# A change to a kernel

A Trainium2 kernel in Tile for eight cores. Each change is traced through the code before it is run; then its result is given, and at the end why.

## The inputs

From the reference program:

~~~python
kernel_name = 'mk_flamingo_gated_d1_seqx_r2_437b8b'
~~~

The reference program's inputs, by name, type and shape, before any split over the cores:

~~~text
x: bfloat16 [8, 1024, 512]
ctx_768: bfloat16 [8, 1024, 384]
g_xattn: bfloat16 [1]
g_ffn: bfloat16 [1]
L0_xattn_Wq: bfloat16 [512, 512]
L0_xattn_Wk: bfloat16 [384, 512]
L0_xattn_Wv: bfloat16 [384, 512]
L0_xattn_Wo: bfloat16 [512, 512]
L0_xattn_bo: bfloat16 [512]
L0_ffn_Wq: bfloat16 [512, 512]
L0_ffn_bq: bfloat16 [512]
L0_ffn_Wk: bfloat16 [512, 512]
L0_ffn_bk: bfloat16 [512]
L0_ffn_Wv: bfloat16 [512, 512]
L0_ffn_bv: bfloat16 [512]
L0_ffn_Wp: bfloat16 [512, 512]
L0_ffn_bp: bfloat16 [512]
L0_ffn_Wr: bfloat16 [15, 512]
L0_ffn_br: bfloat16 [15]
L0_ffn_Ws: bfloat16 [2, 512]
L0_ffn_bs: bfloat16 [2]
L0_ffn_temperature: bfloat16 [16, 1, 1]
L0_ffn_query_embedding: bfloat16 [16, 1, 32]
~~~

## The kernel

This version passes the check below. Parts that the changes do not touch are left out, as marked.

~~~python
from concourse import bass, mybir
from concourse.masks import make_identity
BF = mybir.dt.bfloat16
F32 = mybir.dt.float32
I32 = mybir.dt.int32
AF = mybir.ActivationFunctionType
ALU = mybir.AluOpType
AX = mybir.AxisListType
GROUPS = [list(range(8))]
LN_EPS = 1e-5
F_SHIFT = -28.0
R_LO = 1e-30
# ... lines 13 to 16 left out
def exact_path(tc, ins, out):
    nc = tc.nc
    V, S, T, G, SP = nc.vector, nc.scalar, nc.tensor, nc.gpsimd, nc.sync
    gd = nc.dram_tensor("gath_exact", [8, 128, 4096], BF)
    def bcast(ap, p=128):
        return ap.unsqueeze(0).to_broadcast([p] + list(ap.shape))
    with tc.sbuf_pool(name="ec", bufs=1) as ec, tc.sbuf_pool(name="ew", bufs=2) as ew, \
            tc.psum_pool(name="es", bufs=2) as es, tc.psum_pool(name="et", bufs=1) as et, \
            tc.psum_pool(name="em", bufs=2) as em:
        def load(nm, shape, src, tag=None):
# ... lines 27 to 33 left out
        x_sb = load("e_x", [128, 8, 512], ins["x"][0].rearrange("(t p) d -> p t d", p=128))
        c_sb = load("e_c", [128, 8, 384], ins["ctx_768"][0].rearrange("(t p) d -> p t d", p=128))
        ident = ec.tile([128, 128], BF, name="e_id")
        make_identity(nc, ident[:])
        nhalf = ec.tile([128, 16], F32, name="e_nh")
        V.memset(nhalf[:], -0.5)
        g2 = ec.tile([128, 2], BF, name="e_g2")
        SP.dma_start(out=g2[:, 0:1], in_=bcast(ins["g_xattn"][:]))
        SP.dma_start(out=g2[:, 1:2], in_=bcast(ins["g_ffn"][:]))
# ... lines 43 to 54 left out
        def tpose(dst, srcs, p=128):
# ... lines 56 to 62 left out
        def norm_T(dst, src):
            for t in range(8):
                st = ew.tile([128, 6], F32, name="e_st")
                mv = ew.tile([128, 2], F32, name="e_mv")
                V.bn_stats(st[:], src[:, t, :])
                V.bn_aggr(mv[:], st[:])
                rs = ew.tile([128, 1], F32, name="e_rs")
                G.tensor_scalar(rs[:], mv[:, 1:2], 1.0, LN_EPS, op0=ALU.mult, op1=ALU.add)
                G.tensor_tensor(rs[:], rs[:], nhalf[:, 0:1], op=ALU.pow)
                xn = ew.tile([128, 512], BF, name="e_xn")
# ... lines 73 to 88 left out
        def attend(dst, qT, kT, v, nh, hd, scale):
            for t in range(8):
                for h in range(nh):
                    r0, ct = (h * hd) % 128, (h * hd) // 128
# ... lines 93 to 106 left out
                    for k in range(8):
                        T.matmul(o[:, 0:hd], pT[:, k, :], v[:, k, h * hd:(h + 1) * hd], start=k == 0, stop=k == 7)
                    V.tensor_scalar(dst[:, t, h * hd:(h + 1) * hd], o[:, 0:hd], sm[:], None, op0=ALU.mult)
        cT = ec.tile([128, 3, 1024], BF, name="e_cT")
        xT = ec.tile([128, 4, 1024], BF, name="e_xT")
        qT = ec.tile([128, 4, 1024], BF, name="e_qT")
        kT = ec.tile([128, 4, 1024], BF, name="e_kT")
        v = ec.tile([128, 8, 512], BF, name="e_v")
        o = ec.tile([128, 8, 512], BF, name="e_o")
        x2 = ec.tile([128, 8, 512], F32, name="e_x2")
        rows_T(cT, c_sb, 3)
        norm_T(xT, x_sb)
        cols(qT, load_w("L0_xattn_Wq", 4), 4, xT)
        cols(kT, load_w("L0_xattn_Wk", 3), 3, cT)
        rows(cT, load_w("L0_xattn_Wv", 3), 3, lambda t, p: V.tensor_copy(v[:, t, :], p[:]))
        attend(o, qT, kT, v, 8, 64, 64 ** -0.5)
        rows_T(xT, o, 4)
        bo = load_b("L0_xattn_bo", ins["L0_xattn_bo"][:], 512)
        def add_x(t, p):
            V.tensor_tensor(x2[:, t, :], p[:], bo[:], op=ALU.add)
            V.scalar_tensor_tensor(x2[:, t, :], x2[:, t, :], tg[:, 0:1], x_sb[:, t, :], op0=ALU.mult, op1=ALU.add)
        rows(xT, load_w("L0_xattn_Wo", 4), 4, add_x)
        norm_T(xT, x2)
        def load_wT(nm):
            w = load_w(nm, 4)
            wT = ec.tile([128, 4, 512], BF, name="e_wT", tag="wT")
            for it in range(4):
                tpose(wT[:, it, :].rearrange("p (a o) -> p a o", a=4), [w[:, a, it * 128:(it + 1) * 128] for a in range(4)])
            return wT
        bias = {n: load_b(f"L0_ffn_{n}", ins[f"L0_ffn_{n}"][:], 512) for n in ("bq", "bk", "bv", "bp")}
        qe = load_b("L0_ffn_query_embedding", ins["L0_ffn_query_embedding"][:, 0, :].flatten(), 512)
        def heads(ap):
            return ap.rearrange("p (h d) -> p h d", d=32)
        def q_row(t, p):
            q = ew.tile([128, 512], F32, name="e_q")
            V.tensor_tensor(q[:], p[:], bias["bq"][:], op=ALU.add)
            sq = ew.tile([128, 512], F32, name="e_sq")
            V.tensor_tensor(sq[:], q[:], q[:], op=ALU.mult)
            n = ew.tile([128, 16], F32, name="e_n")
            V.tensor_reduce(n[:], heads(sq[:]), axis=AX.X, op=ALU.add)
            G.tensor_tensor(n[:], n[:], nhalf[:], op=ALU.pow)
            V.tensor_tensor(heads(q[:]), heads(q[:]), n[:].unsqueeze(2).to_broadcast([128, 16, 32]), op=ALU.mult)
            V.tensor_tensor(o[:, t, :], q[:], qe[:], op=ALU.add)
        rows(xT, load_wT("L0_ffn_Wq"), 4, q_row)
        rows_T(qT, o, 4)
        def k_row(t, p):
            q = ew.tile([128, 512], F32, name="e_q")
            V.tensor_tensor(q[:], p[:], bias["bk"][:], op=ALU.add)
            V.tensor_tensor(heads(o[:, t, :]), heads(q[:]), sp[:].unsqueeze(2).to_broadcast([128, 16, 32]), op=ALU.mult)
        rows(xT, load_wT("L0_ffn_Wk"), 4, k_row)
        rows_T(kT, o, 4)
        rows(xT, load_wT("L0_ffn_Wv"), 4, lambda t, p: V.tensor_tensor(v[:, t, :], p[:], bias["bv"][:], op=ALU.add))
        attend(o, qT, kT, v, 16, 32, 1.0)
        rows_T(xT, o, 4)
        wrs = ec.tile([17, 512], BF, name="e_wrs")
        SP.dma_start(out=wrs[0:15, :], in_=ins["L0_ffn_Wr"][:, :])
        SP.dma_start(out=wrs[15:17, :], in_=ins["L0_ffn_Ws"][:, :])
        brs = ec.tile([128, 17], BF, name="e_brs")
        SP.dma_start(out=brs[:, 0:15], in_=bcast(ins["L0_ffn_br"][:]))
        SP.dma_start(out=brs[:, 15:17], in_=bcast(ins["L0_ffn_bs"][:]))
# ... lines 167 to 169 left out
        def gate(t, p):
# ... lines 171 to 177 left out
            V.tensor_scalar(e[:, 0:15], l[:, 0:15], m8[:, 0:1], None, op0=ALU.subtract)
            V.tensor_scalar(e[:, 15:18], m8[:, 0:3], m8[:, 0:1], None, op0=ALU.subtract)
            V.tensor_scalar(e[:, 18:20], l[:, 15:17], m2[:], None, op0=ALU.subtract)
            S.activation(e[:], e[:], AF.Exp)
# ... lines 182 to 185 left out
            V.reciprocal(sm[:, 0:2], sm[:, 0:2])
# ... lines 187 to 194 left out
        for t in range(8):
            p = em.tile([128, 512], F32, name="e_pj")
            for i in range(4):
                T.matmul(p[:, 0:17], xT[:, i, t * 128:(t + 1) * 128], wrsT[:, i, :], start=i == 0, stop=i == 3)
            gate(t, p)
        def fin(t, p):
            q = ew.tile([128, 512], F32, name="e_q")
            V.scalar_tensor_tensor(q[:], p[:], g[:, t:t + 1], bias["bp"][:], op0=ALU.mult, op1=ALU.add)
            V.scalar_tensor_tensor(o[:, t, :], q[:], tg[:, 1:2], x2[:, t, :], op0=ALU.mult, op1=ALU.add)
        rows(xT, load_wT("L0_ffn_Wp"), 4, fin)
        with tc.collective(replica_groups=GROUPS, shared_outs=[gd[:, :, :]], sems=1) as cc:
            (recv,) = cc.sems
            inc = cc.remote_dma_broadcast_einops(gd[:, :, :], o[:].rearrange("p t c -> p (t c)"),
                                                 remote_sem=recv, repeat="R p f -> S R p f")
            cc.wait_inc(recv, inc, acquire=[gd[:, :, :]])
        for r in range(8):
            SP.dma_start(out=out[r, :, :].rearrange("(t p) d -> p t d", p=128),
                         in_=gd[r, :, :].rearrange("p (t d) -> p t d", d=512))
# ... lines 213 to 229 stand in the diff
    c_d = ins["ctx_768"][0]
    from contextlib import ExitStack
    with ExitStack() as es:
        cst = es.enter_context(tc.sbuf_pool(name="cst", bufs=1))
# ... lines 234 to 241 stand in the diff
            turn[kind] += 1
# ... lines 243 to 259 stand in the diff
        wT = [cst.tile([128, 4, 512], BF, name=f"wT{i}") for i in range(4)]
        wrsT = cst.tile([128, 4, 17], BF, name="wrsT")
        wrs = cst.tile([17, 512], BF, name="wrs")
        ident = cst.tile([128, 128], BF, name="ident")
        ones = cst.tile([128, 128], BF, name="ones")
        bo_b = cst.tile([128, 512], BF, name="bo_b")
        bq_b = cst.tile([128, 512], BF, name="bq_b")
        bv_b = cst.tile([128, 512], BF, name="bv_b")
        bp_b = cst.tile([128, 512], BF, name="bp_b")
        qe_b = cst.tile([128, 512], BF, name="qe_b")
# ... lines 270 to 278 stand in the diff
        tg = cst.tile([128, 2], F32, name="tg")
        nhalf = cst.tile([128, 4], F32, name="nhalf")
        rr = cst.tile([128, 192], F32, name="rr")
        rx = rr[:, 0:64].rearrange("p (c a q h) -> p c a q h", c=4, a=4, q=2)
        rf = rr[:, 64:192].rearrange("p (c a q h) -> p c a q h", c=4, a=4, q=2)
        def bcast(ap, p=128):
# ... lines 285 to 315 stand in the diff
        SP.dma_start(out=wrs[0:15, :], in_=ins["L0_ffn_Wr"][:, :])
# ... lines 317 to 322 stand in the diff
        G.memset(vx[:, :, :, 64:65], 1.0)
        G.memset(vf[:, :, :, 32:33], 1.0)
        def transpose4(dst, srcs, eng=None):
            n = len(srcs)
            p = bank("mm", [128, 4, 128], BF)
            for i, s in enumerate(srcs):
                T.transpose(p[:, i, :], s, ident[:])
            if eng is S:
                S.copy(dst, p[:, 0:n, :])
# ... lines 332 to 376 stand in the diff
        def wrs_transpose():
            p = bank("mm", [128, 4, 18], BF)
            for i in range(4):
                T.transpose(p[:, i, 0:17], wrs[:, i * 128:(i + 1) * 128], ident[0:17, 0:17])
            V.tensor_copy(wrsT[:], p[:, :, 0:17])
# ... lines 382 to 387 stand in the diff
                for j in range(2):
                    kt = 2 * kp + k
                    T.matmul(s[:, j, k, :], kT[64 * j:64 * j + 64, pr, kt * 128:(kt + 1) * 128],
                             qT[64 * j:64 * j + 64, pr, c * 256:(c + 1) * 256],
                             start=True, stop=True, skip_group_check=True)
            p = pp.tile([128, 2, 2, 256], BF, name="p")
            S.activation(p[:], s[:], AF.Exp, scale=64 ** -0.5)
            P[("x", c, pr, kp)] = p
# ... lines 396 to 402 stand in the diff
            for k in range(2):
                for j in range(2):
                    for q in range(2):
                        T.matmul(a[:, q, j, :], p[:, j, k, q * 128:(q + 1) * 128], vx[:, 2 * kp + k, 2 * pr + j, 0:65],
                                 start=kp == 0 and k == 0 and j == 0 and q == 0, stop=kp == 3 and k == 1,
                                 skip_group_check=True)
            if kp == 3:
                r = rx[:, c, pr]
# ... lines 411 to 436 stand in the diff
                    for q in range(2):
                        T.matmul(a[:, q, 2 * u + j, :], p[:, j, k, q * 128:(q + 1) * 128],
                                 vf[:, 2 * kp + k, 4 * Q + 2 * u + j, 0:33],
# ... lines 440 to 459 stand in the diff
            transpose4(oT[t][:], [o[:, t % 2, i * 128:(i + 1) * 128] for i in range(4)])
        def xp2(t):
            p = bank("mm", [128, 512], F32)
            o = oT.pop(t)
# ... lines 464 to 475 stand in the diff
                ct = 2 * cp + j
                for i in range(4):
                    T.matmul(p[:, j, :], wT[0][:, i, ct * 128:(ct + 1) * 128], late["ynT"][:, i, c * 256:(c + 1) * 256],
                             start=i == 0, stop=i == 3, skip_group_check=True)
            for j in range(2):
                ct = 2 * cp + j
                V.tensor_scalar(fkT[:, ct, c * 256:(c + 1) * 256], p[:, j, :], bk_f[:, ct:ct + 1], spk[:, ct:ct + 1],
                                op0=ALU.add, op1=ALU.mult)
        def f_v(t):
            p = bank("mm", [128, 512], F32)
            for i in range(4):
                T.matmul(p[:], late["ynT"][:, i, t * 128:(t + 1) * 128], wT[1][:, i, :], start=i == 0, stop=i == 3)
            V.tensor_tensor(vf[:, t, :, 0:32], p[:].rearrange("p (h d) -> p h d", d=32),
                            bv_b[:].rearrange("p (h d) -> p h d", d=32), op=ALU.add)
        qrow = {}
# ... lines 491 to 504 stand in the diff
            y = wk.tile([128, 32], F32, name="qy")
            u = wk.tile([128, 32], F32, name="qu")
            h = wk.tile([128, 32], F32, name="qh")
            V.tensor_scalar(u[:].bitcast(I32), a[:].bitcast(I32), 1, None, op0=ALU.logical_shift_right)
            V.tensor_scalar(y[:].bitcast(I32), u[:].bitcast(I32), -1.0, float(0x5F3759DF), op0=ALU.mult, op1=ALU.add)
            V.tensor_scalar(h[:], a[:], -0.5, None, op0=ALU.mult)
            for _ in range(3):
                V.tensor_tensor(u[:], y[:], y[:], op=ALU.mult)
# ... lines 513 to 519 stand in the diff
                G.tensor_tensor(qb[:], m[:], qe_b[:], op=ALU.add)
                qrow[(c, i)] = qb
        def f_q3(t):
            qb = qrow.pop((t // 2, t % 2))
            if t == 0:
                late["fqT"] = cst.tile([128, 4, 1024], BF, name="fqT", tag="A")
            transpose4(late["fqT"][:, :, t * 128:(t + 1) * 128], [qb[:, k * 128:(k + 1) * 128] for k in range(4)])
        hT = {}
        def fp0(c, Q):
            if Q == 0:
                hT[c] = wk.tile([128, 2, 4, 128], BF, name="hT")
            p = bank("mm", [128, 4, 128], BF)
            for i in range(2):
                T.transpose(p[:, i, :], osb[("f", c)][:, i, Q * 128:(Q + 1) * 128], ident[:])
            V.tensor_copy(hT[c][:, :, Q, :], p[:, 0:2, :])
        gt = {}
        def fp1(c):
            lg = bank("mm", [128, 2, 17], F32)
            for i in range(2):
                for k in range(4):
                    T.matmul(lg[:, i, :], hT[c][:, i, k, :], wrsT[:, k, :], start=i == 0 and k == 0, stop=k == 3,
                             skip_group_check=True)
            n = 2
            ls = wk.tile([128, n, 17], F32, name="ls")
            V.tensor_tensor(ls[:], lg[:], brs_b[:].unsqueeze(1).to_broadcast([128, n, 17]), op=ALU.add)
            e = wk.tile([128, n, 20], F32, name="e")
            m8 = wk.tile([128, n, 8], F32, name="m8")
            m2 = wk.tile([128, n], F32, name="m2")
            for i in range(n):
                V.max(m8[:, i, :], ls[:, i, 0:15])
            V.tensor_tensor(m2[:], ls[:, :, 15], ls[:, :, 16], op=ALU.max)
            V.tensor_tensor(e[:, :, 0:15], ls[:, :, 0:15], m8[:, :, 0:1].to_broadcast([128, n, 15]), op=ALU.subtract)
# ... lines 552 to 561 stand in the diff
            V.tensor_reduce(sm[:, :, 2], e[:, :, 15:18], axis=AX.X, op=ALU.add)
            rc = wk.tile([128, n, 2], F32, name="rc")
            V.reciprocal(rc[:], sm[:, :, 0:2])
            sw = wk.tile([128, n, 2], F32, name="sw")
            V.tensor_tensor(sw[:], e[:, :, 18:20], rc[:, :, 1:2].to_broadcast([128, n, 2]), op=ALU.mult)
            g = wk.tile([128, n], F32, name="g")
            gs = wk.tile([128, n], F32, name="gs")
# ... lines 569 to 572 left out
            V.tensor_tensor(g[:], g[:], gs[:], op=ALU.add)
            V.tensor_scalar(g[:], g[:], 2.0, tg[:, 1:2], op0=ALU.mult, op1=ALU.mult)
            gt[c] = g
            gt[("res", c)] = wk.tile([128, 2, 512], BF, name="res")
        def fp3(c, i):
            p = bank("mm", [128, 512], F32)
            for k in range(4):
# ... lines 580 to 600 stand in the diff
        flag = fl.tile([128, 1], I32, name="flag")
        flags = fl.tile([128, 8, 1], I32, name="flags")
        fsum = fl.tile([128, 1], I32, name="fsum")
        def in_range(lo, hi, k):
            V.tensor_scalar(okm[:, lo:hi], rr[:, lo:hi], R_LO, None, op0=ALU.is_ge)
            V.scalar_tensor_tensor(okm[:, lo:hi], rr[:, lo:hi], R_HI, okm[:, lo:hi], op0=ALU.is_le, op1=ALU.mult)
            V.tensor_reduce(cnt[:, k:k + 1], okm[:, lo:hi], axis=AX.X, op=ALU.add)
        def share_flag():
            V.tensor_tensor(cntb[:], cnt[:, 0:1], cnt[:, 1:2], op=ALU.add)
            p = bank("mm", [128, 1], F32)
            T.matmul(p[:], ones[:], cntb[:], start=True, stop=True)
            V.tensor_scalar(flag[:], p[:], float(128 * 192) - 0.5, None, op0=ALU.is_lt)
            with tc.collective(replica_groups=GROUPS, shared_outs=[flags[:]], sems=1) as cc:
                (recv,) = cc.sems
                inc = cc.remote_dma_broadcast_einops(flags[:], flag[:], remote_sem=recv, repeat="R p f -> S p R f")
# ... lines 616 to 627 stand in the diff
            V.tensor_scalar(tg[:], tg[:], -2.0, 1.0, op0=ALU.mult, op1=ALU.add)
# ... lines 629 to 753 stand in the diff
~~~

## The check

Each version is built for the chip and then run in the instruction-level simulator with its race detector on. The run must end, and the outputs must be finite and agree with the reference within bounds. A version can fail by a data race, a semaphore race, a deadlock, NaN or inf, wrong values, a read of memory that it has not written, or a refusal by the build. The simulator fills memory that was never written with NaN and refuses most reads of bytes that still belong to an earlier tile. Tile gives a tile its slot at its first write; tiles of one tag take their slots in the order in which the code first writes them, while other ready work may be reordered; a deadlock over slots is found when the kernel is built.

## Change 1, to the kernel above

~~~diff
--- before.py
+++ after.py
@@ -213,17 +213,11 @@
 def kernel(tc, ins, outs):
     nc = tc.nc
     out = outs[0]
-    V, S, T, G, SP = nc.vector, nc.scalar, nc.tensor, nc.gpsimd, nc.sync
-    x_d = ins["x"][0]
-    c_d = ins["ctx_768"][0]
-    sizes = [2, 2, 2, 1, 1]
-    gath = [nc.dram_tensor(f"gath{i}", [8, 128, 512 * n], BF) for i, n in enumerate(sizes)]
-    from contextlib import ExitStack
     with tc.sbuf_pool(name="fl", bufs=1) as fl:
-        bad = main_path(tc, ins, out, gath, fl)
+        bad = main_path(tc, ins, out, fl)
     with tc.If(bad != 0):
         exact_path(tc, ins, out)
-def main_path(tc, ins, out, gath, fl):
+def main_path(tc, ins, out, fl):
     nc = tc.nc
     V, S, T, G, SP = nc.vector, nc.scalar, nc.tensor, nc.gpsimd, nc.sync
     x_d = ins["x"][0]
@@ -234,8 +228,8 @@
         wk = es.enter_context(tc.sbuf_pool(name="wk", bufs=2))
         pp = es.enter_context(tc.sbuf_pool(name="pp", bufs=10))
         ps = es.enter_context(tc.psum_pool(name="ps", bufs=1))
-        ring = {"s": [0, 2], "av": [6, 4], "mm": [7, 5]}
-        turn = {"s": 0, "av": 0, "mm": 0}
+        ring = {"s": [0, 2], "ax": [6, 4], "af": [4], "mm": [7, 5]}
+        turn = {"s": 0, "ax": 0, "af": 0, "mm": 0}
         def bank(kind, shape, dt):
             r = ring[kind]
             b = r[turn[kind] % len(r)]
@@ -243,17 +237,17 @@
             n = "x".join(str(v) for v in shape[1:]) + ("b" if dt == BF else "")
             nm = f"{kind}{b}_{n}"
             return ps.tile(shape, dt, name=nm, tag=nm, offset=b * 2048)
-        x_sb = cst.tile([128, 8, 512], BF, name="x_sb")
+        x_sb = cst.tile([128, 8, 512], BF, name="x_sb", tag="G0")
         x2 = cst.tile([128, 8, 512], F32, name="x2")
         c_sb = cst.tile([128, 8, 384], BF, name="c_sb", tag="A")
         cT = cst.tile([128, 3, 1024], BF, name="cT", tag="Y")
-        xnT = cst.tile([128, 4, 1024], BF, name="xnT")
+        xnT = cst.tile([128, 4, 1024], BF, name="xnT", tag="G1")
         wq = cst.tile([128, 4, 512], BF, name="wq", tag="B")
         wkk = cst.tile([128, 3, 512], BF, name="wkk")
         wv = cst.tile([128, 3, 512], BF, name="wv")
         wo = cst.tile([128, 4, 512], BF, name="wo")
-        qT = cst.tile([128, 4, 1024], BF, name="qT")
-        kT = cst.tile([128, 4, 1024], BF, name="kT")
+        qT = cst.tile([128, 4, 1024], BF, name="qT", tag="G2")
+        kT = cst.tile([128, 4, 1024], BF, name="kT", tag="G3")
         vx = cst.tile([128, 8, 8, 66], BF, name="vx")
         fkT = cst.tile([128, 4, 1024], BF, name="fkT")
         vf = cst.tile([128, 8, 16, 34], BF, name="vf")
@@ -270,9 +264,9 @@
         brs_b = cst.tile([128, 17], BF, name="brs_b")
         bk_c = cst.tile([128, 4], BF, name="bk_c")
         bk_f = cst.tile([128, 4], F32, name="bk_f")
-        tm_c = cst.tile([128, 4], BF, name="tm_c")
+        tm_r = cst.tile([128, 16], BF, name="tm_r")
         spk = cst.tile([128, 4], F32, name="spk")
-        sp1 = cst.tile([128, 4], F32, name="sp1")
+        sp1 = cst.tile([128, 16], F32, name="sp1")
         bps = cst.tile([128, 512], F32, name="bps")
         bos = cst.tile([128, 512], F32, name="bos")
         g2 = cst.tile([128, 2], BF, name="g2")
@@ -285,31 +279,29 @@
             return ap.unsqueeze(0).to_broadcast([p] + list(ap.shape))
         SP.dma_start(out=x_sb[:, 0, :], in_=x_d[0:128, :])
         S.dma_start(out=x_sb[:, 1, :], in_=x_d[128:256, :])
-        with nc.allow_non_contiguous_dma(reason="tiny per-partition parameters"):
-            tv = ins["L0_ffn_temperature"][:, 0, 0].rearrange("(t g) -> g t", g=4)
-            for g in range(4):
-                G.dma_start(out=tm_c[g * 32:(g + 1) * 32, :], in_=tv[g:g + 1, :].to_broadcast([32, 4]))
-            G.dma_start(out=g2[:, 0:1], in_=bcast(ins["g_xattn"][:]))
-            G.dma_start(out=g2[:, 1:2], in_=bcast(ins["g_ffn"][:]))
-            G.dma_start(out=bk_c[:], in_=ins["L0_ffn_bk"][:].rearrange("(t p) -> p t", p=128))
-        SP.dma_start(out=c_sb[:, 0:4, :], in_=c_d[0:512, :].rearrange("(t p) c -> p t c", p=128))
+        SP.dma_start(out=tm_r[:], in_=bcast(ins["L0_ffn_temperature"][:, 0, 0]))
+        S.dma_start(out=c_sb[:, 0:2, :], in_=c_d[0:256, :].rearrange("(t p) c -> p t c", p=128))
+        SP.dma_start(out=g2[:, 0:1], in_=bcast(ins["g_xattn"][:]))
+        SP.dma_start(out=g2[:, 1:2], in_=bcast(ins["g_ffn"][:]))
+        SP.dma_start(out=c_sb[:, 2:4, :], in_=c_d[256:512, :].rearrange("(t p) c -> p t c", p=128))
         S.dma_start(out=wkk[:], in_=ins["L0_xattn_Wk"][:, :].rearrange("(a p) o -> p a o", p=128))
         SP.dma_start(out=wq[:], in_=ins["L0_xattn_Wq"][:, :].rearrange("(a p) o -> p a o", p=128))
-        S.dma_start(out=c_sb[:, 4:8, :], in_=c_d[512:1024, :].rearrange("(t p) c -> p t c", p=128))
+        SP.dma_start(out=c_sb[:, 4:8, :], in_=c_d[512:1024, :].rearrange("(t p) c -> p t c", p=128))
         SP.dma_start(out=wv[:], in_=ins["L0_xattn_Wv"][:, :].rearrange("(a p) o -> p a o", p=128))
         SP.dma_start(out=x_sb[:, 2:4, :], in_=x_d[256:512, :].rearrange("(t p) c -> p t c", p=128))
-        SP.dma_start(out=x_sb[:, 4:8, :], in_=x_d[512:1024, :].rearrange("(t p) c -> p t c", p=128))
         wraw = []
         def load_raw(nm):
-            w = wk.tile([128, 4, 512], BF, name="wraw", bufs=3)
+            w = wk.tile([128, 4, 512], BF, name="wraw", bufs=2)
             SP.dma_start(out=w[:], in_=ins[nm][:, :].rearrange("(a p) i -> p a i", p=128))
             wraw.append(w)
         load_raw("L0_ffn_Wk")
+        load_raw("L0_ffn_Wq")
         SP.dma_start(out=wo[:], in_=ins["L0_xattn_Wo"][:, :].rearrange("(a p) o -> p a o", p=128))
         SP.dma_start(out=bo_b[:], in_=bcast(ins["L0_xattn_bo"][:]))
+        with nc.allow_non_contiguous_dma(reason="tiny per-partition parameters"):
+            SP.dma_start(out=bk_c[:], in_=ins["L0_ffn_bk"][:].rearrange("(t p) -> p t", p=128))
         SP.dma_start(out=bp_b[:], in_=bcast(ins["L0_ffn_bp"][:]))
-        for nm in ("L0_ffn_Wq", "L0_ffn_Wv", "L0_ffn_Wp"):
-            load_raw(nm)
+        SP.dma_start(out=x_sb[:, 4:8, :], in_=x_d[512:1024, :].rearrange("(t p) c -> p t c", p=128))
         SP.dma_start(out=bq_b[:], in_=bcast(ins["L0_ffn_bq"][:]))
         SP.dma_start(out=qe_b[:], in_=bcast(ins["L0_ffn_query_embedding"][:, 0, :].flatten()))
         SP.dma_start(out=bv_b[:], in_=bcast(ins["L0_ffn_bv"][:]))
@@ -317,6 +309,8 @@
         SP.dma_start(out=wrs[15:17, :], in_=ins["L0_ffn_Ws"][:, :])
         SP.dma_start(out=brs_b[:, 0:15], in_=bcast(ins["L0_ffn_br"][:]))
         SP.dma_start(out=brs_b[:, 15:17], in_=bcast(ins["L0_ffn_bs"][:]))
+        load_raw("L0_ffn_Wv")
+        load_raw("L0_ffn_Wp")
         make_identity(nc, ident[:])
         V.memset(nhalf[:], -0.5)
         V.memset(ones[:], 1.0)
@@ -332,45 +326,56 @@
             else:
                 V.tensor_copy(dst, p[:, 0:n, :])
         xn = {}
-        def ln_rows(src, key):
-            st = wk.tile([128, 6], F32, name="st", bufs=4)
-            mv = wk.tile([128, 2], F32, name="mv", bufs=4)
-            rs = wk.tile([128, 1], F32, name="rs", bufs=4)
-            V.bn_stats(st[:], src)
-            V.bn_aggr(mv[:], st[:])
-            G.tensor_scalar(rs[:], mv[:, 1:2], 1.0, LN_EPS, op0=ALU.mult, op1=ALU.add)
-            G.tensor_tensor(rs[:], rs[:], nhalf[:, 0:1], op=ALU.pow)
-            xn[key] = wk.tile([128, 512], BF, name="xn", bufs=4)
-            V.tensor_scalar(xn[key][:], src, mv[:, 0:1], rs[:], op0=ALU.subtract, op1=ALU.mult)
-        def ln_T(dst, t, key, eng=None):
-            v = xn.pop(key)
-            transpose4(dst[:, :, t * 128:(t + 1) * 128], [v[:, i * 128:(i + 1) * 128] for i in range(4)], eng)
-        def x_ln(t):
-            ln_rows(x_sb[:, t, :], ("x", t))
+        def ln_a(src, c, key):
+            mv = wk.tile([128, 2, 2], F32, name="mv", bufs=3)
+            rs = wk.tile([128, 2], F32, name="rs", bufs=3)
+            for i in range(2):
+                st = wk.tile([128, 6], F32, name="st", bufs=4)
+                V.bn_stats(st[:], src[:, 2 * c + i, :])
+                V.bn_aggr(mv[:, i, :], st[:])
+            G.tensor_scalar(rs[:], mv[:, :, 1], 1.0, LN_EPS, op0=ALU.mult, op1=ALU.add)
+            G.tensor_tensor(rs[:], rs[:], nhalf[:, 0:2], op=ALU.pow)
+            xn[(key, c)] = (mv, rs)
+        def ln_b(src, c, key):
+            mv, rs = xn.pop((key, c))
+            for i in range(2):
+                v = wk.tile([128, 512], BF, name="xn", bufs=4)
+                V.tensor_scalar(v[:], src[:, 2 * c + i, :], mv[:, i, 0:1], rs[:, i:i + 1], op0=ALU.subtract, op1=ALU.mult)
+                xn[(key, c, i)] = v
+        def ln_c(dst, c, i, key):
+            v = xn.pop((key, c, i))
+            t = 2 * c + i
+            transpose4(dst[:, :, t * 128:(t + 1) * 128], [v[:, k * 128:(k + 1) * 128] for k in range(4)])
+        def x_lna(c):
+            ln_a(x_sb, c, "x")
+        def x_lnb(c):
+            ln_b(x_sb, c, "x")
+        def x_lnc(c):
+            for i in range(2):
+                ln_c(xnT, c, i, "x")
+        def x_res(t):
             G.tensor_tensor(x2[:, t, :], x_sb[:, t, :], bos[:], op=ALU.add)
-        def x_lnT(t):
-            ln_T(xnT, t, ("x", t))
         def ctx_tile(t, eng=None):
             transpose4(cT[:, :, t * 128:(t + 1) * 128], [c_sb[:, t, i * 128:(i + 1) * 128] for i in range(3)], eng)
-        def x_q(cp, c, eng=None):
+        def x_q(ct0, n, c, eng=None):
             p = bank("mm", [128, 2, 256], F32)
-            for j in range(2):
-                ct = 2 * cp + j
+            for j in range(n):
+                ct = ct0 + j
                 for i in range(4):
                     T.matmul(p[:, j, :], wq[:, i, ct * 128:(ct + 1) * 128], xnT[:, i, c * 256:(c + 1) * 256],
                              start=i == 0, stop=i == 3, skip_group_check=True)
-            (S.copy if eng is S else V.tensor_copy)(qT[:, 2 * cp:2 * cp + 2, c * 256:(c + 1) * 256], p[:])
+            (S.copy if eng is S else V.tensor_copy)(qT[:, ct0:ct0 + n, c * 256:(c + 1) * 256], p[:, 0:n, :])
         def x_k(ct, c, eng=None):
             p = bank("mm", [128, 512], F32)
             for i in range(3):
                 T.matmul(p[:], wkk[:, i, ct * 128:(ct + 1) * 128], cT[:, i, c * 512:(c + 1) * 512],
                          start=i == 0, stop=i == 2)
             (S.copy if eng is S else V.tensor_copy)(kT[:, ct, c * 512:(c + 1) * 512], p[:])
-        def x_v(t):
+        def x_v(t, eng=None):
             p = bank("mm", [128, 512], F32)
             for i in range(3):
                 T.matmul(p[:], cT[:, i, t * 128:(t + 1) * 128], wv[:, i, :], start=i == 0, stop=i == 2)
-            V.tensor_copy(vx[:, t, :, 0:64], p[:].rearrange("p (h d) -> p h d", d=64))
+            (S.copy if eng is S else V.tensor_copy)(vx[:, t, :, 0:64], p[:].rearrange("p (h d) -> p h d", d=64))
         def w_transpose(wi, it):
             transpose4(wT[wi][:, it, :].rearrange("p (a o) -> p a o", a=4),
                        [wraw[(0, 2, 1, 3)[wi]][:, ot, it * 128:(it + 1) * 128] for ot in range(4)])
@@ -382,6 +387,7 @@
         P = {}
         acc = {}
         osb = {}
+        late = {}
         def x_s(c, pr, kp):
             s = bank("s", [128, 2, 2, 256], F32)
             for k in range(2):
@@ -396,7 +402,7 @@
         def x_av(c, pr, kp):
             p = P.pop(("x", c, pr, kp))
             if kp == 0:
-                acc["x"] = bank("av", [128, 2, 2, 65], F32)
+                acc["x"] = bank("ax", [128, 2, 2, 65], F32)
                 if pr == 0:
                     osb[("x", c)] = wk.tile([128, 2, 512], BF, name="osx")
             a = acc["x"]
@@ -411,26 +417,29 @@
                 V.reciprocal(r, a[:, :, :, 64])
                 V.tensor_tensor(osb[("x", c)][:, :, pr * 128:(pr + 1) * 128].rearrange("p q (h d) -> p q h d", d=64),
                                 a[:, :, :, 0:64], r.unsqueeze(3).to_broadcast([128, 2, 2, 64]), op=ALU.mult)
-        def f_s(c, Q, kp):
-            ss = [bank("s", [128, 2, 2, 256], F32) for _ in range(2)]
+        def f_s(c, Q, kp, us):
+            ss = {u: bank("s", [128, 2, 2, 256], F32) for u in us}
             for k in range(2):
-                for j in range(4):
-                    kt = 2 * kp + k
-                    T.matmul(ss[j // 2][:, j % 2, k, :], fkT[32 * j:32 * j + 32, Q, kt * 128:(kt + 1) * 128],
-                             late["fqT"][32 * j:32 * j + 32, Q, c * 256:(c + 1) * 256],
-                             start=True, stop=True, skip_group_check=True, tile_position=(32 * j, 0))
-            for u in range(2):
+                for u in us:
+                    for h in range(2):
+                        j, kt = 2 * u + h, 2 * kp + k
+                        T.matmul(ss[u][:, h, k, :], fkT[32 * j:32 * j + 32, Q, kt * 128:(kt + 1) * 128],
+                                 late["fqT"][32 * j:32 * j + 32, Q, c * 256:(c + 1) * 256],
+                                 start=True, stop=True, skip_group_check=True, tile_position=(32 * j, 0))
+            for u in us:
                 p = pp.tile([128, 2, 2, 256], BF, name="p")
                 S.activation(p[:], ss[u][:], AF.Exp, bias=F_SHIFT)
                 P[("f", c, Q, kp, u)] = p
-        def f_av(c, Q, kp, u, first, last, mode):
+        def f_av(c, Q, kp, u):
+            split = c < 2
             p = P.pop(("f", c, Q, kp, u))
+            first, last = split or kp == 0, split or kp == 3
             if first and u == 0:
-                acc["f"] = bank("av", [128, 2, 4, 33], F32)
+                acc["f"] = bank("af", [128, 2, 4, 33], F32)
                 if Q == 0 and kp == 0:
+                    osb[("f", c)] = wk.tile([128, 2, 512], BF, name="osf")
                     if c == 0:
-                        late["part"] = cst.tile([128, 4, 264], F32, name="part", tag="B")
-                    osb[("f", c)] = wk.tile([128, 2, 512], BF, name="osf")
+                        late["part"] = cst.tile([128, 2, 4, 264], F32, name="part", tag="B")
             a = acc["f"]
             for k in range(2):
                 for j in range(2):
@@ -440,20 +449,20 @@
                                  start=first and u == 0 and k == 0 and j == 0 and q == 0,
                                  stop=last and k == 1, skip_group_check=True)
             if last and u == 1:
-                pv = late["part"][:, Q].rearrange("p (q h d) -> p q h d", q=2, h=4)
-                if mode == "save":
-                    V.tensor_copy(pv, a[:])
-                    return
                 src = a[:]
-                if mode == "add":
-                    V.tensor_tensor(pv, pv, a[:], op=ALU.add)
+                if split:
+                    pv = late["part"][:, c, Q].rearrange("p (q h d) -> p q h d", q=2, h=4)
+                    if kp == 0:
+                        V.tensor_copy(pv, a[:])
+                    else:
+                        V.tensor_tensor(pv, pv, a[:], op=ALU.add)
                     src = pv
-                r = rf[:, c, Q]
-                V.reciprocal(r, src[:, :, :, 32])
-                V.tensor_tensor(osb[("f", c)][:, :, Q * 128:(Q + 1) * 128].rearrange("p q (h d) -> p q h d", d=32),
-                                src[:, :, :, 0:32], r.unsqueeze(3).to_broadcast([128, 2, 4, 32]), op=ALU.mult)
+                if kp == 3:
+                    r = rf[:, c, Q]
+                    V.reciprocal(r, src[:, :, :, 32])
+                    V.tensor_tensor(osb[("f", c)][:, :, Q * 128:(Q + 1) * 128].rearrange("p q (h d) -> p q h d", d=32),
+                                    src[:, :, :, 0:32], r.unsqueeze(3).to_broadcast([128, 2, 4, 32]), op=ALU.mult)
         oT = {}
-        late = {}
         def xp1(t):
             o = osb[("x", t // 2)]
             oT[t] = wk.tile([128, 4, 128], BF, name="oT", bufs=3)
@@ -464,12 +473,16 @@
             for i in range(4):
                 T.matmul(p[:], o[:, i, :], wo[:, i, :], start=i == 0, stop=i == 3)
             V.scalar_tensor_tensor(x2[:, t, :], p[:], tg[:, 0:1], x2[:, t, :], op0=ALU.mult, op1=ALU.add)
-            ln_rows(x2[:, t, :], ("y", t))
-            G.tensor_tensor(x2[:, t, :], x2[:, t, :], bps[:], op=ALU.add)
+        def y_lna(c):
+            ln_a(x2, c, "y")
+        def y_lnb(c):
+            ln_b(x2, c, "y")
         def xp3(t):
             if t == 0:
                 late["ynT"] = cst.tile([128, 4, 1024], BF, name="ynT", tag="Y")
-            ln_T(late["ynT"], t, ("y", t))
+            ln_c(late["ynT"], t // 2, t % 2, "y")
+        def x_bp(t):
+            G.tensor_tensor(x2[:, t, :], x2[:, t, :], bps[:], op=ALU.add)
         def f_k(cp, c):
             p = bank("mm", [128, 2, 256], F32)
             for j in range(2):
@@ -491,14 +504,18 @@
         def f_q1(t):
             c, i = t // 2, t % 2
             if i == 0:
-                qrow[c] = [wk.tile([128, 2, 512], F32, name="qr"), wk.tile([128, 32], F32, name="qs")]
+                qrow[c] = [wk.tile([128, 2, 512], F32, name="qr", bufs=1), wk.tile([128, 32], F32, name="qs")]
             qr, qs = qrow[c]
             p = bank("mm", [128, 512], F32)
             for k in range(4):
                 T.matmul(p[:], late["ynT"][:, k, t * 128:(t + 1) * 128], wT[2][:, k, :], start=k == 0, stop=k == 3)
             V.tensor_tensor(qr[:, i, :], p[:], bq_b[:], op=ALU.add)
-            sq = wk.tile([128, 512], F32, name="sq")
+            sq = wk.tile([128, 512], F32, name="sq", bufs=3)
             G.tensor_tensor(sq[:], qr[:, i, :], qr[:, i, :], op=ALU.mult)
+            qrow[(c, i, "sq")] = sq
+        def f_q1b(t):
+            c, i = t // 2, t % 2
+            qs, sq = qrow[c][1], qrow.pop((c, i, "sq"))
             V.tensor_reduce(qs[:, i * 16:(i + 1) * 16], sq[:].rearrange("p (h d) -> p h d", d=32), axis=AX.X, op=ALU.add)
         def f_q2(c):
             qr, a = qrow[c]
@@ -513,7 +530,7 @@
                 V.tensor_tensor(u[:], u[:], h[:], op=ALU.mult)
                 V.scalar_tensor_tensor(y[:], u[:], 1.5, y[:], op0=ALU.add, op1=ALU.mult)
             for i in range(2):
-                m = wk.tile([128, 512], F32, name="sq")
+                m = wk.tile([128, 512], F32, name="sq", bufs=3)
                 G.tensor_tensor(m[:].rearrange("p (h d) -> p h d", d=32), qr[:, i, :].rearrange("p (h d) -> p h d", d=32),
                                 y[:, i * 16:(i + 1) * 16].unsqueeze(2).to_broadcast([128, 16, 32]), op=ALU.mult)
                 qb = wk.tile([128, 512], BF, name="qb", bufs=4)
@@ -552,10 +569,11 @@
             V.tensor_tensor(e[:, :, 15:18], m8[:, :, 0:3], m8[:, :, 0:1].to_broadcast([128, n, 3]), op=ALU.subtract)
             V.tensor_tensor(e[:, :, 18:20], ls[:, :, 15:17], m2[:].unsqueeze(2).to_broadcast([128, n, 2]), op=ALU.subtract)
             gt[c] = e
+        def fp1e(c):
+            S.activation(gt[c][:], gt[c][:], AF.Exp)
         def fp2(c):
             n = 2
             e = gt[c]
-            S.activation(e[:], e[:], AF.Exp)
             sm = wk.tile([128, n, 3], F32, name="sm")
             V.tensor_reduce(sm[:, :, 0], e[:, :, 0:15], axis=AX.X, op=ALU.add)
             V.tensor_reduce(sm[:, :, 1], e[:, :, 18:20], axis=AX.X, op=ALU.add)
@@ -580,21 +598,15 @@
                 T.matmul(p[:], hT[c][:, i, k, :], wT[3][:, k, :], start=k == 0, stop=k == 3)
             V.scalar_tensor_tensor(gt[("res", c)][:, i, :], p[:], gt[c][:, i:i + 1], x2[:, 2 * c + i, :],
                                    op0=ALU.mult, op1=ALU.add)
-        def send(gi, c, lo, hi):
-            gd = gath[gi]
-            with tc.collective(replica_groups=GROUPS, shared_outs=[gd[:, :, :]], sems=1) as cc:
+        def send(c, i):
+            t = 2 * c + i
+            gd = cst.tile([128, 8, 512], BF, name=f"gd{t}", tag=f"G{t % 4}")
+            with tc.collective(replica_groups=GROUPS, shared_outs=[gd[:]], sems=1) as cc:
                 (recv,) = cc.sems
-                inc = cc.remote_dma_broadcast_einops(
-                    gd[:, :, :], gt[("res", c)][:, lo:hi, :].rearrange("p t c -> p (t c)"),
-                    remote_sem=recv, repeat="R p f -> S R p f")
-                cc.wait_inc(recv, inc, acquire=[gd[:, :, :]])
-            r0 = (2 * c + lo) * 128
-            for r in range(0, 8, 2):
-                for t in range(hi - lo):
-                    eng = SP if (r // 2) % 2 == 0 else G
-                    eng.dma_start(
-                        out=out[r:r + 2, r0 + t * 128:r0 + (t + 1) * 128, :].rearrange("r p d -> p r d"),
-                        in_=gd[r:r + 2, :, t * 512:(t + 1) * 512].rearrange("r p d -> p r d"))
+                inc = cc.remote_dma_broadcast_einops(gd[:], gt[("res", c)][:, i, :], remote_sem=recv,
+                                                     repeat="R p f -> S p R f")
+                cc.wait_inc(recv, inc, acquire=[gd[:]])
+            SP.dma_start(out=out[:, t * 128:(t + 1) * 128, :].rearrange("r p d -> p r d"), in_=gd[:])
         cnt = fl.tile([128, 3], F32, name="cnt")
         cntb = fl.tile([128, 1], BF, name="cntb")
         okm = fl.tile([128, 192], F32, name="okm")
@@ -616,12 +628,16 @@
                 cc.wait_inc(recv, inc, acquire=[flags[:]])
             V.tensor_reduce(fsum[:], flags[:, :, 0], axis=AX.X, op=ALU.max)
         def params():
-            V.scalar_tensor_tensor(sp1[:], tm_c[:], -1.0, tm_c[:], op0=ALU.mult, op1=ALU.min)
+            V.scalar_tensor_tensor(sp1[:], tm_r[:], -1.0, tm_r[:], op0=ALU.mult, op1=ALU.min)
             S.activation(sp1[:], sp1[:], AF.Exp)
             S.activation(sp1[:], sp1[:], AF.Ln, bias=1.0)
             S.activation(tg[:], g2[:], AF.Exp, scale=2.0)
-            V.scalar_tensor_tensor(spk[:], tm_c[:], 0.0, sp1[:], op0=ALU.max, op1=ALU.add)
-            V.tensor_scalar(spk[:], spk[:], 32.0 ** -0.5, None, op0=ALU.mult)
+        def params2():
+            V.scalar_tensor_tensor(sp1[:], tm_r[:], 0.0, sp1[:], op0=ALU.max, op1=ALU.add)
+            for g in range(4):
+                V.tensor_scalar(spk[32 * g:32 * g + 32, :],
+                                sp1[32 * g:32 * g + 32, :].rearrange("p (t g) -> p t g", g=4)[:, :, g],
+                                32.0 ** -0.5, None, op0=ALU.mult)
             V.tensor_copy(bk_f[:], bk_c[:])
             V.tensor_scalar(tg[:], tg[:], 1.0, None, op0=ALU.add)
             V.reciprocal(tg[:], tg[:])
@@ -629,125 +645,133 @@
         def scaled_biases():
             V.tensor_scalar(bos[:], bo_b[:], tg[:, 0:1], None, op0=ALU.mult)
             V.tensor_scalar(bps[:], bp_b[:], tg[:, 1:2], None, op0=ALU.mult)
+        xs = [(c, pr, kp) for c in range(4) for pr in range(4) for kp in range(4)]
+        fu = [(c, Q, kp, u) for c, kps in ((0, (0,)), (0, (1,)), (1, (0,)), (1, (1,)))
+              for kp in kps for Q in range(4) for u in range(2)]
+        units = [("x",) + v for v in xs[:32]]
+        for i in range(32):
+            units.append(("x",) + xs[32 + i])
+            units.append(("f",) + fu[i])
+        quads = [(c, Q, kp) for kp in (2, 3) for c in range(2) for Q in range(4)]
+        quads += [(c, Q, kp) for c in range(2, 4) for Q in range(4) for kp in range(4)]
+        bgx, bgf = {}, {}
+        def at(i, *tasks):
+            bgx.setdefault(i, []).extend(tasks)
+        def af(i, *tasks):
+            bgf.setdefault(i, []).extend(tasks)
+        at(0, (ctx_tile, 4, S), (ctx_tile, 5, S), (x_q, 1, 1, 0), (ctx_tile, 6, S), (ctx_tile, 7, S), (x_k, 0, 1, S))
+        at(1, (x_k, 1, 0, S), (x_v, 0))
+        at(2, (x_v, 1), (x_v, 2, S), (x_q, 2, 2, 0))
+        at(3, (x_k, 1, 1, S), (x_v, 3))
+        at(4, (x_v, 4), (x_k, 2, 0, S))
+        at(5, (x_v, 5, S), (x_v, 6), (params2,))
+        at(6, (x_k, 2, 1, S), (x_v, 7), (x_lna, 1))
+        at(7, (x_lnb, 1), (x_k, 3, 0, S), (scaled_biases,))
+        at(8, (x_lnc, 1), (x_res, 0), (x_res, 1))
+        at(9, (x_k, 3, 1, S))
+        at(10, (x_q, 0, 2, 1))
+        at(12, (x_q, 2, 2, 1))
+        for it in range(4):
+            at(11 + it, (w_transpose, 0, it))
+            at(14 + it, (w_transpose, 2, it))
+            at(26 + it, (w_transpose, 1, it))
+            af(9 + it, (w_transpose, 3, it))
+        af(13, (wrs_transpose,))
+        at(14, (x_res, 2)); at(16, (x_res, 3)); at(32, (x_res, 4)); at(34, (x_res, 5)); at(52, (x_res, 6)); at(54, (x_res, 7))
+        at(22, (x_lna, 2)); at(24, (x_lnb, 2)); at(25, (x_lnc, 2)); at(27, (x_q, 0, 2, 2)); at(29, (x_q, 2, 2, 2))
+        at(23, (x_lna, 3)); at(26, (x_lnb, 3)); at(28, (x_lnc, 3)); at(30, (x_q, 0, 2, 3)); at(32, (x_q, 2, 2, 3))
+        for c, b, add in ((0, 18, at), (1, 34, at), (2, 65, at), (3, 0, af)):
+            h = 1 if add is at else 0
+            add(b, (xp1, 2 * c), (xp1, 2 * c + 1))
+            add(b + 1, (xp2, 2 * c))
+            add(b + 1 + h, (xp2, 2 * c + 1), (y_lna, c))
+            add(b + 2 + 2 * h, (y_lnb, c))
+            add(b + 3 + 2 * h, (xp3, 2 * c), (xp3, 2 * c + 1))
+            add(b + 4 + 3 * h, (f_k, 0, c))
+            add(b + 4 + 4 * h, (f_k, 1, c))
+            add(b + 6 + 5 * h, (x_bp, 2 * c))
+            add(b + 7 + 5 * h, (x_bp, 2 * c + 1))
+        def q_tasks(add, b, c, g):
+            add(b, (f_q1, 2 * c))
+            add(b + g, (f_q1, 2 * c + 1))
+            add(b + 2 * g, (f_q1b, 2 * c))
+            add(b + 3 * g, (f_q1b, 2 * c + 1), (f_q2, c))
+            add(b + 6 * g, (f_q3, 2 * c), (f_q3, 2 * c + 1))
+        q_tasks(at, 24, 0, 1)
+        q_tasks(at, 54, 1, 1)
+        q_tasks(af, 5, 2, 1)
+        q_tasks(af, 18, 3, 1)
+        at(31, (f_v, 0)); at(32, (f_v, 1)); at(45, (f_v, 2)); at(47, (f_v, 3))
+        at(78, (f_v, 4)); at(80, (f_v, 5)); af(5, (f_v, 6)); af(6, (f_v, 7))
+        def post_tasks(b, c):
+            af(b, (fp1, c)); af(b + 1, (fp1e, c)); af(b + 2, (fp2, c))
+            af(b + 3, (fp3, c, 0)); af(b + 4, (fp3, c, 1), (send, c, 0)); af(b + 5, (send, c, 1))
+        post_tasks(15, 0)
+        post_tasks(22, 1)
+        post_tasks(35, 2)
+        af(40, (in_range, 0, 160, 0))
         EP = mybir.EngineType
-        with tc.manual_schedule(engines={EP.PE, EP.Activation}):
-            ln_rows(x_sb[:, 0, :], ("x", 0))
-            ln_rows(x_sb[:, 1, :], ("x", 1))
+        with tc.manual_schedule(engines={EP.PE, EP.Activation, EP.DVE, EP.Pool}):
+            x_lna(0)
             params()
-            for t in range(4):
-                ctx_tile(t, S)
-            x_lnT(0)
-            x_lnT(1)
+            ctx_tile(0, S)
+            ctx_tile(1, S)
+            x_lnb(0)
+            ctx_tile(2, S)
+            ctx_tile(3, S)
+            x_lnc(0)
             x_k(0, 0, S)
-            x_q(0, 0)
-            xs = [(c, pr, kp) for c in range(4) for pr in range(4) for kp in range(4)]
-            fs = [(0, Q, kp) for Q in range(4) for kp in range(2)]
-            fs += [(0, Q, kp) for Q in range(4) for kp in range(2, 4)]
-            fs += [(c, Q, kp) for c in range(1, 4) for Q in range(4) for kp in range(4)]
-            bgx, bgf = {}, {}
-            def at(i, fn, *a):
-                bgx.setdefault(i, []).append((fn, a))
-            def af(i, fn, *a):
-                bgf.setdefault(i, []).append((fn, a))
-            at(0, ctx_tile, 4); at(0, ctx_tile, 5); at(0, ctx_tile, 6); at(0, ctx_tile, 7); at(0, x_k, 0, 1)
-            at(1, x_k, 1, 0); at(2, x_v, 0); at(2, x_v, 1); at(3, x_k, 1, 1); at(3, x_q, 1, 0)
-            at(4, x_v, 2); at(4, x_v, 3); at(5, x_k, 2, 0); at(5, x_v, 4); at(6, x_v, 5); at(6, x_k, 2, 1)
-            at(7, x_v, 6); at(7, x_v, 7); at(8, x_k, 3, 0); at(9, x_k, 3, 1)
-            at(7, scaled_biases)
-            at(8, x_ln, 2); at(9, x_ln, 3); at(11, x_lnT, 2); at(11, x_lnT, 3)
-            at(12, x_q, 0, 1); at(14, x_q, 1, 1)
-            for t in range(2):
-                at(12 + t, lambda t=t: G.tensor_tensor(x2[:, t, :], x_sb[:, t, :], bos[:], op=ALU.add))
-            for j in range(4):
-                at(16 + 2 * j, x_ln, 4 + j); at(18 + 2 * j, x_lnT, 4 + j)
-            at(26, x_q, 0, 2); at(27, x_q, 1, 2)
-            at(28, x_q, 0, 3); at(29, x_q, 1, 3)
-            for it in range(4):
-                at(12 + it, w_transpose, 0, it)
-                at(22 + it, w_transpose, 2, it)
-                at(36 + it, w_transpose, 1, it)
-                at(44 + it, w_transpose, 3, it)
-            at(48, wrs_transpose)
-            for c in range(3):
-                b = 16 * c + 20
-                for i in range(2):
-                    t = 2 * c + i
-                    at(b + 2 * i, xp1, t); at(b + 1 + 2 * i, xp2, t); at(b + 4 + 2 * i, xp3, t)
-                at(b + 8, f_k, 0, c); at(b + 9, f_k, 1, c)
-            for i in range(2):
-                at(32 + i, f_q1, i)
-                at(44 + i, f_q3, i)
-            at(35, f_q2, 0)
-            for t in range(4):
-                at(50 + 2 * t, f_v, t)
-            for i in range(2):
-                t = 6 + i
-                af(i, xp1, t); af(i, xp2, t); af(2 + i, xp3, t)
-            af(4, f_k, 0, 3); af(5, f_k, 1, 3)
-            for t in range(4, 8):
-                af(t + 2, f_v, t)
-            for c in range(1, 4):
-                b = {1: 6, 2: 20, 3: 34}[c]
-                if c == 1:
-                    b = 10 - 4
-                for i in range(2):
-                    af(b + i, f_q1, 2 * c + i)
-                    af(b + 6 + i, f_q3, 2 * c + i)
-                af(b + 3, f_q2, c)
-            for c in range(3):
-                b = 16 * (c + 1) + 3
-                af(b, fp1, c); af(b + 2, fp2, c)
-                af(b + 3, fp3, c, 0); af(b + 4, fp3, c, 1)
-                af(b + 5, send, c, c, 0, 2)
-            af(60, in_range, 0, 64 + 96, 0)
+            x_q(0, 1, 0)
+            def score(n):
+                un = units[n]
+                if un[0] == "x":
+                    x_s(*un[1:])
+                else:
+                    f_s(un[1], un[2], un[3], (un[4],))
             pend = []
-            def do_av(st):
-                if st[0] == "x":
-                    x_av(*st[1:])
-                    return
-                c, Q, kp, u = st[1:]
-                if c == 0:
-                    f_av(c, Q, kp, u, kp % 2 == 0, kp % 2 == 1, "save" if kp < 2 else "add")
-                else:
-                    f_av(c, Q, kp, u, kp == 0, kp == 3, "plain")
-            x_s(*xs[0])
-            for i, st in enumerate(xs):
-                if i + 1 < len(xs):
-                    x_s(*xs[i + 1])
-                pend.append(("x",) + st)
-                if len(pend) > 1 and i >= 5:
-                    do_av(pend.pop(0))
-                if len(pend) > 1 and i >= 8:
-                    do_av(pend.pop(0))
-                for fn, a in bgx.get(i, []):
+            def do_av():
+                un = pend.pop(0)
+                (x_av if un[0] == "x" else f_av)(*un[1:])
+            score(0)
+            for i, un in enumerate(units):
+                if i == 32:
+                    ring["ax"] = [6]
+                if i + 1 < len(units):
+                    score(i + 1)
+                pend.append(un)
+                if len(pend) > 1 and i >= 6:
+                    do_av()
+                if len(pend) > 1 and i >= 9:
+                    do_av()
+                for fn, *a in bgx.get(i, []):
                     fn(*a)
             while pend:
-                do_av(pend.pop(0))
-            ring.update(s=[0, 2, 4], av=[6], mm=[7])
-            f_s(*fs[0])
-            for i, st in enumerate(fs):
-                if i + 1 < len(fs):
-                    f_s(*fs[i + 1])
-                for u in range(2):
-                    pend.append(("f",) + st + (u,))
+                do_av()
+            ring.update(s=[0, 2, 4], af=[6], mm=[7])
+            f_s(*quads[0], (0, 1))
+            for i, st in enumerate(quads):
+                if i + 1 < len(quads):
+                    f_s(*quads[i + 1], (0, 1))
+                pend += [("f",) + st + (u,) for u in range(2)]
                 if len(pend) > 2:
-                    for u in range(2):
-                        do_av(pend.pop(0))
-                    pc, pQ, pk = fs[i - 1]
+                    do_av()
+                    do_av()
+                    pc, pQ, pk = quads[i - 1]
                     if pk == 3:
-                        bgf.setdefault(i + 1, []).append((fp0, (pc, pQ)))
-                for fn, a in bgf.get(i, []):
+                        bgf.setdefault(i + 1, []).insert(0, (fp0, pc, pQ))
+                for fn, *a in bgf.get(i, []):
                     fn(*a)
             ring.update(mm=[7, 0, 1, 2, 3])
             while pend:
-                do_av(pend.pop(0))
+                do_av()
             fp0(3, 3)
             fp1(3)
             in_range(160, 192, 1)
             share_flag()
+            fp1e(3)
             fp2(3)
             for i in range(2):
                 fp3(3, i)
-                send(3 + i, 3, i, i + 1)
+                send(3, i)
         bad = nc.values_load(fsum[0:1, 0:1], min_val=0, max_val=1)
     return bad
~~~

### Trace

1. Hunks in order.
- `kernel` and `main_path` lose `gath` and the DRAM gather tensors.
- PSUM ring `av` splits into `ax` [6,4] and `af` [4].
- `x_sb`, `xnT`, `qT`, `kT` get tags G0 to G3.
- `tm_c` becomes `tm_r` [128,16]; `sp1` widens to 16.
- Load order changes; `wraw` goes to bufs=2; DMAs move from G to SP.
- Layer norm is split into `ln_a/b/c`, two rows at a time, and `x_res` is new; `x_q` takes `ct0, n`; `x_v` takes an engine.
- `f_s` takes `us`; `f_av` derives `split`; `part` becomes [128,2,4,264].
- `y_lna`, `y_lnb`, `x_bp`, `f_q1b`, `fp1e` and `params2` are split out; `qr` goes to bufs=1, `sq` to 3.
- `send` gathers into SBUF `gd{t}`, tag `G{t % 4}`.
- The schedule is rewritten, and DVE and Pool are now kept in code order.

2. Names. `kernel` no longer uses `ExitStack`, `x_d` or `sizes`; `main_path` keeps its own import and `x_d`. `late = {}` moves up before its users. Task tuples such as `(params2,)` unpack with `for fn, *a in`. No name is left unbound.

3. Space. `part` is 2·4·264·4 = 8448 bytes against 4224, so slot B grows by 4224. `wraw` gives back 4096, one `qr` gives back 4096, and `sq` adds 2048. Every G tile is 8·512·2 = 4·1024·2 = 8192 bytes, so `gd` adds nothing. The total falls by about 2 KiB, apart from tiny tiles.

4. `wraw` with two slots. The order stays Wk, Wq, Wv, Wp, and `(0, 2, 1, 3)[wi]` still gives Wk, Wv, Wq, Wp. The Wv load waits for `w_transpose(0, it)` at 11 to 14, and Wp for `w_transpose(2, it)` at 14 to 17. Could a waiting load hold up something those transposes need? Every other input load stands earlier on SP, and SP is not in the manual schedule. Wv is used at 26 and Wp at af 9, so no cycle forms.

5. Temperature. Old `spk[32g.., t]` came from element 4t+g. New `sp1` viewed as `(t g)` at `[:, :, g]` is also 4t+g. Input and output start at the same quadrant 32g. `params2` runs at 5, before `scaled_biases` at 7 and `f_k` at 25; its tail line completes tanh in `tg`. The values agree.

6. Cross attention prefix. Score n+1 is issued in iteration n. Unit 2 (keys 512 up) at i=1 needs `x_k(0,1)`: run at 0, after `ctx_tile` 4 to 7. Unit 4 at i=3 needs `x_q(1,1,0)` at 0 and `x_k(1,0)` at 1. Unit 8 at i=7 needs `x_q(2,2,0)` at 2 and `x_k(2,0)` at 4. Unit 14 at i=13 needs `x_k(3,1)` at 9. Unit 16 at i=15 needs `x_q` for c=1 at 10 and 12; unit 32 at i=31 needs 27. The first `x_av` is at i=6, with vx rows 0 and 1 done by 2; kp=3 is at i=9, with row 7 written at 6. `p` tiles peak at 7 pending plus 1, under 10.

7. Steady state. From i=13 one unit stays pending, so the AV of unit n runs at n+1. Units 33+2m are `fu[m]`. Unit 33 is scored at 32: `fqT` is written by `f_q3` at 30 and `fkT` c=0 by `f_k` at 25 and 26. Its AV at 34 has vf rows 0 and 1 from 31 and 32. Unit 49 (kp=1), scored at 48, has `f_k(·,1)` at 41 and 42 and vf at 45 and 47. Unit 65 (c=1), scored at 64, has `f_q3` at 60.

8. Quads. Index 0 needs `f_k(·,2)` at 72 and 73 and vf 4, 5 at 78 and 80. Index 8 is scored at i=7, after af 4; its AV at 9 follows `f_v` at 5 and 6. Index 16 is scored at 15, after `f_q3` at 11; index 32 at 31, after 24. `fp1(0)` at 15 follows `fp0(0,3)` at 13; `fp1(1)` at 22 follows 17; `fp1(2)` at 35 follows 33. `wT[3]` is done at 12 and `wrsT` at 13.

9. PSUM. Does `af` on bank 4 meet a live `ax` on bank 4? The eighth `ax` (c=1, pr=3) is on bank 4 and ends with unit 31 at i=32, before `af` starts at 34; `ring["ax"] = [6]` already holds for unit 32's AV at 33. In `f_av`, u=0 starts the bank, clearing its bits, and u=1 overwrites on k=0 and adds on k=1. The Trainium skill's PSUM page says that a second `first_mm` in the bank would spoil the first group if that is still open; here only one is issued per Q and kp. In `f_s` heads h=0 and h=1 lie 2048 bytes apart, so the two row tiles of one s tile write different banks. After the loop, s on 4 and 5 follows finished tiles.

10. Does strict DVE and Pool order deadlock over slots? Where a tag's reuse follows the last reader in code order, no cycle forms.
- `mv`: x0, x1, y0 (read 22), x2, x3 with three slots; x2 takes x0's, x3 x1's. Free.
- `qr`: read out in `f_q2` at 27, next written at 54; then af 5 to 8, then 18.
- `sq`: two live, the third for m0, the fourth after `f_q1b(0)`.
- `osf`: c=2 is first written at i=20, c=0 last read at 13.
- `hT`: c=2 at 21, c=0 last read in `fp3(0,1)` at 19.
- `part`: first written at i=36, `wq` last read at 32.
- `ynT` at 23, `cT` last read at 9.
All run forward.

11. Residual. `x_res(0)` at 8 follows `bos` at 7; `xp2(0)` at 19 follows it; `y_lnb(0)` at 22 precedes `x_bp(0)` at 29. For c=3, `y_lnb` at af 2 precedes `x_bp` at 6. `x_sb`'s last read is `x_res(7)` at 54.

12. `gd` in SBUF. `send(0,0)` is at af 19, after all readers of `x_sb`, `xnT` (32), `qT` and `kT` (unit loop). `gd4` reuses `gd0`'s slot, whose last reader is the SP store. Could a faster peer write into a slot not yet free here? `shared_outs=[gd[:]]` declares the written tile, and `acquire=[gd[:]]` orders the store; peer readiness is inside the collective, which is not printed. The layout "S p R f" matches `flags`, and `out` viewed as `p r d` matches [128,8,512]. DMAs reach SBUF with partitions in dim 0.

13. Collectives come in the same order on every core: six sends, flag, two sends. `res` for c=2 is written at 38, long after the c=0 sends at 19 and 20. No circular wait appears.

14. Weighing. The riskiest access is a peer's write into a reused G slot; `shared_outs=[gd[:]]` is the line that closes it, as far as the print shows. Nothing else failed in the trace. The forecast is a pass, with the remaining doubt on slot reuse across cores.

Verdict before the run: it passes the check (chance of passing: 77 in 100).

### Result

The version passed the check.

## Why change 1 passed

A near version deadlocked:

~~~text
concourse.bass_interp.DeadlockException: Deadlock detected!
Tile part_1239 (needed by I-1299, InstTensorCopy from kernel.py::456) is waiting for a slot of tag 'B' of pool 'cst' (bufs=1); all of that tag's slots are held by wq_114.
Tile af4_2x4x33_1338 (needed by I-1339, InstMatmult from kernel.py::447) is waiting for a slot of tag 'af4_2x4x33' (without tag= or offset=, a tile's tag is its name) of pool 'ps' (bufs=1); all of that tag's slots are held by af4_2x4x33_1237.
If the tiles on a line above must be live at the same time, raise bufs= for their tag or give some of them another tag.
[cut]
~~~

From that version to this one:

~~~diff
--- before.py
+++ after.py
@@ -680,5 +680,5 @@
         at(14, (x_res, 2)); at(16, (x_res, 3)); at(32, (x_res, 4)); at(34, (x_res, 5)); at(52, (x_res, 6)); at(54, (x_res, 7))
         at(22, (x_lna, 2)); at(24, (x_lnb, 2)); at(25, (x_lnc, 2)); at(27, (x_q, 0, 2, 2)); at(29, (x_q, 2, 2, 2))
-        at(44, (x_lna, 3)); at(46, (x_lnb, 3)); at(48, (x_lnc, 3)); at(52, (x_q, 0, 2, 3)); at(54, (x_q, 2, 2, 3))
+        at(23, (x_lna, 3)); at(26, (x_lnb, 3)); at(28, (x_lnc, 3)); at(30, (x_q, 0, 2, 3)); at(32, (x_q, 2, 2, 3))
         for c, b, add in ((0, 18, at), (1, 34, at), (2, 65, at), (3, 0, af)):
             h = 1 if add is at else 0
~~~

It holds because `wq` is read for the last time before `part` is first written. Both carry `tag="B"` in `cst` with bufs=1, and a tile gets its slot at its first write.

The first write of `part` is `V.tensor_copy(pv, a[:])`. Units 33 and 35 are `fu[0]` and `fu[1]`; from i=13 the AV of unit n runs at n+1, so the copy comes at i=36. The last reader of `wq` is `x_q` for c=3, now at 30 and 32.

The near version had it at 52 and 54. Its message fits: `part_1239` waits for `wq_114`. The next accumulator, `af4_2x4x33_1338` (Q=1, whose u=0 is `fu[2]`, unit 37, at i=38), waits for `af4_2x4x33_1237`, which only the blocked copy would free. `EP.PE` is in `tc.manual_schedule`, so the late `x_q` matmuls stand behind that accumulator's matmul on PE, and the cycle closes.

The rule comes from the message and the check's slot statement: under a fixed engine order and with bufs=1 for the shared tag, every reader of the old tile must stand, on its own engine, ahead of everything that waits on the new tile's first write. Before change 1, `x_q` ended at 29 and `part` was written only after the x loop.

On a chip. No chip run of this version is shown, and a pass in the simulator leaves that open.

The trace in hindsight. The forecast was right. Step 10 decided it: "`part`: first written at i=36, `wq` last read at 32"; both numbers recount.

Step 4 is false in "Every other input load stands earlier on SP": `x_sb[:, 1, :]`, `c_sb[:, 0:2, :]` and `wkk` are loaded on S, though earlier. Step 9 is false in "only one is issued per Q and kp": for c=2 and 3 `split` is false, so one is issued per Q, at kp=0. Its "u=1 overwrites on k=0" is too wide for the same reason: for c=2 and 3 that holds only at kp=0, and at later kp both u=0 and u=1 add. The conclusion stands.

Step 12 left peer readiness for a reused G slot to unprinted collective code. The pass settles that doubt for the simulator only.

To carry over. When a change moves a tile's first write earlier in a hand-ordered schedule and that tile shares a bufs=1 tag, find the old tile's last reader and check that it stands, on its own engine, ahead of everything that waits on that first write.
